# A change to a kernel

A Trainium2 kernel in raw Bass. Each change is traced through the code before it is run; then its result is given, and at the end why.

## The inputs

From the reference program:

~~~python
kernel_name = 'mk_seq_postln_d1_jaxref_r8_7ab0b0'
_drawn_inputs = setup_inputs
def setup_inputs(seed: int=0):
    np.random.seed(seed)
    _w = jnp.asarray
    def _L0_attn_setup():
        import jax, jax.numpy as jnp
        import numpy as np
        import math
        HIDDEN = 128
        HEADS = 16
        HEAD = HIDDEN // HEADS
        B, N = (2, 256)
        NEG_INF = -10000.0
        key = jax.random.key(seed)
        k1, k2, k3, k4, k5 = jax.random.split(key, 5)
        s = 1.0 / math.sqrt(HIDDEN)
        return {'encodings': jax.random.normal(k1, (B, N, HIDDEN), dtype=jnp.float32), 'attn_w': jax.random.uniform(k2, (3 * HIDDEN, HIDDEN), minval=-s, maxval=s, dtype=jnp.float32), 'attn_b': jax.random.uniform(k3, (3 * HIDDEN,), minval=-s, maxval=s, dtype=jnp.float32), 'out_w': jax.random.uniform(k4, (HIDDEN, HIDDEN), minval=-s, maxval=s, dtype=jnp.float32), 'out_b': jax.random.uniform(k5, (HIDDEN,), minval=-s, maxval=s, dtype=jnp.float32)}
    _L0_attn_in = _L0_attn_setup()
    def _L0_ffn_setup():
        import jax, jax.numpy as jnp
        import numpy as np
        INT8_MAX = 127.0
        def _absmax_scale(x, axes):
            amax = jnp.max(jnp.abs(x), axis=axes, keepdims=True)
            return jnp.maximum(amax, 1e-12) / INT8_MAX
        key = jax.random.key(seed)
        k1, k2 = jax.random.split(key)
        lhs = jax.random.normal(k1, (4, 1024, 128), dtype=jnp.float32)
        rhs = jax.random.normal(k2, (128, 128), dtype=jnp.float32)
        return {'lhs': lhs, 'rhs': rhs}
    _L0_ffn_in = _L0_ffn_setup()
    _d = {'L0_attn_encodings': _L0_attn_in['encodings'], 'L0_attn_attn_w': _L0_attn_in['attn_w'], 'L0_attn_attn_b': _L0_attn_in['attn_b'], 'L0_attn_out_w': _L0_attn_in['out_w'], 'L0_attn_out_b': _L0_attn_in['out_b'], 'L0_ffn_rhs': _L0_ffn_in['rhs']}
    _x0 = _d['L0_attn_encodings']
    _d['L0_attn_encodings'] = jax.random.normal(jax.random.fold_in(jax.random.key(seed), 1), (16, 256, 128), dtype=_x0.dtype)
    del _x0
    return _d
def setup_inputs(seed=0):
    import zlib
    import numpy as np
    out = dict(_drawn_inputs(seed))
    spreads = {}
    factors = {}
    for name, (base, spread) in spreads.items():
        noise = np.random.default_rng([zlib.crc32(name.encode()), seed]).standard_normal(out[name].shape)
        drawn = base * np.exp(spread * noise) if base else spread * noise
        out[name] = jnp.asarray(drawn.astype(out[name].dtype))
    for name, factor in factors.items():
        out[name] = (out[name] * factor).astype(out[name].dtype)
    return out
~~~

## The kernel

This version passes the check below. Parts that the changes do not touch are left out, as marked.

~~~python
import concourse.bass as bass
from concourse import mybir
from contextlib import ExitStack
F32 = mybir.dt.float32
BF16 = mybir.dt.bfloat16
ACT = mybir.ActivationFunctionType
ALU = mybir.AluOpType
AX = mybir.AxisListType
NBATCH, TOK, DIM = 16, 256, 128
HEADS, HD = 16, 8
PAIRS = HEADS // 2
TILES = TOK // 128
KB = 64
PARTS = 3
PRODUCTS = ((0, 0), (2, 0), (0, 1), (0, 2), (1, 0), (1, 1))
NPROD, ROWS = len(PRODUCTS), 2 * HD
FIRST_LOADS, READS, WRITES = 3 * NPROD, NPROD, 2 * PARTS
K_PLANE = ROWS * PAIRS * 2 * TOK
LAST_ROW, SHIFT_ROW = NPROD * ROWS, 124
DEPTH = SHIFT_ROW + 4
FIRST_WARM, SECOND_WARM = 4, 8
QK_RING, XT_RING, RING = 4, 4, 3
SCALE = float(HD) ** -0.5
MASKED = -1e30
MAGIC = 12582912.0
INT8_MAX = 127.0
EPS = 1e-5
FULL, ENDS, THIRD = 0, 1, 2
UNITS = [(kind, 4 * g + o) for g in range(2) for kind, o in ((FULL, 0), (FULL, 2), (ENDS, 0), (ENDS, 2), (THIRD, 0))]
NU = len(UNITS)
LEAD = 6
def pieces(u):
    kind, p0 = UNITS[u]
    if kind == FULL:
        return [(p0 + j, 0, TOK * j) for j in range(2)]
    if kind == ENDS:
        return [(p0 + j, blk, TOK * j + at) for j in range(2) for blk, at in ((1, 0), (3, 3 * KB))]
    return [(p0 + j, 2, 2 * KB * j) for j in range(4)]
PV_GROUPS = [(u, u + 1) for u in range(0, NU, 2)]
NPV = len(PV_GROUPS)
PV_OF_UNIT = {u: n for n, us in enumerate(PV_GROUPS) for u in us}
ACT_BANKS, DVE_BANKS = 4, 3
ACT_EXTRAS = {1: [("v", 1), ("zq", -3)], 3: [("q", 4)], 5: [("k", 4)], 7: [("heads", -1)]}
DVE_EXTRAS = {4: [("ffn", -3)], 5: [("pv", -1), ("shift", 1)], 9: [("out", -1)]}
def real(b):
    return 0 <= b < NBATCH
def every_phase():
    return range(-4, NBATCH + 3)
def phases(phase, before={}):
    for b in every_phase():
        if b in before:
            before[b]()
        phase(b)
def max_unit(b, u):
    ahead, unit = divmod(u + LEAD, NU)
    return b + 1 + ahead, unit
def ring_places(unit_of, extras):
    names = []
    for b in every_phase():
        for u in range(NU):
            names.append(unit_of(b, u))
            names += [(what, b + ahead) for what, ahead in extras.get(u, ())]
    return {name: place for place, name in enumerate(n for n in names if real(n[1]))}
ACT_AT = ring_places(lambda b, u: ("exp", b, u), ACT_EXTRAS)
DVE_AT = ring_places(lambda b, u: ("max", *max_unit(b, u)), DVE_EXTRAS)
def build_program(nc, x, xt, wqkv_t, bqkv, wo_t, bo, rhs_t, out):
    ctx = ExitStack()
    with ctx:
        def sb(name, shape, dt=F32):
            return ctx.enter_context(nc.sbuf_tensor(name, shape, dt))
        def ps(name, shape, dt=F32):
            return ctx.enter_context(nc.psum_tensor(name, shape, dt))
        def sem(name):
            return ctx.enter_context(nc.semaphore(name))
# ... lines 75 to 94 left out
        warm = sb("warm", [128, 512], BF16)
        table_taken = sb("table_taken", [128, 1])
        shift_on = sb("shift_on", [128, 2, TOK], BF16)
# ... lines 98 to 100 left out
        qk_rest = sb("qk_rest", [128, 2, TOK])
        qk_parts = [sb(f"qk_parts{i}", [128, PARTS, 2, TOK], BF16) for i in range(2)]
        part = [[qk_parts[i][:, n, :, :] for n in range(PARTS)] for i in range(2)]
        q_move = [sb(f"q_move{i}", [128, PAIRS, TOK], BF16) for i in range(QK_RING)]
        k_stat = [sb(f"k_stat{i}", [128, PAIRS, 2, TOK], BF16) for i in range(QK_RING)]
        v_stat = [sb(f"v_stat{i}", [128, 4, PAIRS, 32]) for i in range(RING)]
        part_max = sb("part_max", [128, 3, PAIRS, 10])
# ... lines 108 to 112 left out
        heads = sb("heads", [128, TILES, DIM])
# ... lines 114 to 123 left out
        stats = [sb(f"stats{n}", [128, TILES, 6]) for n in range(2)]
        moments = [sb(f"moments{n}", [128, TILES, 2]) for n in range(2)]
        rstd = [sb(f"rstd{n}", [128, 3, TILES]) for n in range(2)]
        q_image = [nc.dram_tensor(f"q_image{i}", (PARTS, ROWS, PAIRS * TOK), BF16, kind="Internal").ap()
                   for i in range(QK_RING)]
        k_image = [nc.dram_tensor(f"k_image{i}", (PARTS * K_PLANE + 2 * TOK,), BF16, kind="Internal").ap()
                   for i in range(QK_RING)]
# ... lines 131 to 137 left out
        pool_setup = sem("pool_setup")
        dve_setup = sem("dve_setup")
        pe_setup = sem("pe_setup")
        rows_set = sem("rows_set")
# ... lines 142 to 145 left out
        k0_cast = sem("k0_cast")
        first_loaded = sem("first_loaded")
        warm_zeroed = sem("warm_zeroed")
        warmed = sem("warmed")
        ones_loaded = sem("ones_loaded")
        rows_copied = [sem(f"rows_copied{i}") for i in range(QK_RING)]
        x_loaded = [sem(f"x_loaded{i}") for i in range(RING)]
        xt_loaded = [sem(f"xt_loaded{i}") for i in range(XT_RING)]
        image_written = [sem(f"image_written{i}") for i in range(QK_RING)]
        image_zeroed = [sem(f"image_zeroed{i}") for i in range(QK_RING)]
        qk_loaded = [sem(f"qk_loaded{i}") for i in range(QK_RING)]
# ... lines 157 to 163 left out
        def signal(name, n=1):
            s = sem(name)
            per[name] = n
            return name, s
# ... lines 168 to 183 left out
        o_made = signal("o_made", 2)
        def wait(eng, sig, b, n=None):
            if real(b):
                eng.wait_ge(sig[1], per[sig[0]] * b + (per[sig[0]] if n is None else n))
        def wait_ring(eng, sems, b, each, n=1):
            if real(b):
                eng.wait_ge(sems[b % len(sems)], 16 * (each * (b // len(sems)) + n))
        def split_of(b):
            return first_split if b == 0 else qk_split
        def wait_split(eng, b, n):
            if real(b):
                eng.wait_ge(split_of(b), n + 4 * max(b - 1, 0))
        def wait_written(eng, b):
            if real(b) and b > 0:
                eng.wait_ge(image_written[b % QK_RING], 16 * WRITES * (b // QK_RING + (b % QK_RING > 0)))
        def wait_loaded(eng, b):
            if b == 0:
                eng.wait_ge(first_loaded, 16 * FIRST_LOADS)
            elif real(b):
                eng.wait_ge(qk_loaded[b % QK_RING], 16 * READS * (b // QK_RING + (b % QK_RING > 0)))
        def place_first(eng, product, heads):
            q_part, k_part = PRODUCTS[product]
            row = ROWS * product
            if heads is None:
                eng.dma_start(q_move[0][row:row + ROWS, :, :], qk_parts[0][:, q_part, 0, :]).then_inc(first_loaded, 16)
                return
            for s in heads:
                eng.dma_start(k_stat[0][row + HD * s:row + HD * s + HD, :, s, :],
                              qk_parts[0][64 * s:64 * s + 64, k_part, 1, :]).then_inc(first_loaded, 16)
        def wait_place(eng, semaphore, at, name):
            if real(name[1]):
                eng.wait_ge(semaphore, at[name] + 1)
        POOL_FIRST = 13
        DVE_SETUP = 10
        block = ctx.enter_context(nc.Block())
        @block.sync
        def _(sp):
            def zero_image(i):
                whole = k_image[i][0:PARTS * K_PLANE].rearrange("(r a q) -> r a q", r=128, q=512)
                sp.dma_start(whole, warm[:, :].unsqueeze(1).to_broadcast([128, PARTS * K_PLANE // (128 * 512), 512])).then_inc(image_zeroed[i], 16)
            sp.dma_start(xt_in[0][:, :], xt[0]).then_inc(xt_loaded[0], 16)
            sp.dma_start(bias[:, :], bqkv.rearrange("(p x) w -> x p w", p=PAIRS)).then_inc(bias_in, 16)
            sp.dma_start(xt_in[1][:, :], xt[1]).then_inc(xt_loaded[1], 16)
            sp.wait_ge(warm_zeroed, 1)
            zero_image(1)
            sp.dma_start(wo[:, :], wo_t).then_inc(wo_in, 16)
            sp.dma_start(bo_all[:, :], bo.rearrange("(a n) -> a n", a=1).to_broadcast([128, DIM])).then_inc(wo_in, 16)
            sp.dma_start(bias_in_order[:, :], bqkv).then_inc(bias2_in, 16)
            sp.dma_start(rhst[:, :], rhs_t).then_inc(rhs_in, 16)
            for b in range(2, XT_RING):
                sp.dma_start(xt_in[b][:, :], xt[b]).then_inc(xt_loaded[b], 16)
            def load_xt(b):
                if not real(b) or b < XT_RING:
                    return
                wait_place(sp, act_emptied, ACT_AT, ("v", b - XT_RING))
                sp.dma_start(xt_in[b % XT_RING][:, :], xt[b]).then_inc(xt_loaded[b % XT_RING], 16)
            def load_x(b):
                if not real(b):
                    return
                wait(sp, xb_made, b - RING)
                sp.dma_start(x_in[b % RING][:, :, :],
                             x[b].rearrange("(t p) d -> p t d", p=128)).then_inc(x_loaded[b % RING], 16)
            def write_image(b, n):
                if not real(b) or b == 0:
                    return
                if n == 0:
                    wait_split(sp, b, 1)
                    wait_loaded(sp, b - QK_RING)
                    if b <= QK_RING:
                        sp.wait_ge(image_zeroed[b % QK_RING], 16)
                else:
                    wait_split(sp, b, 2 + n)
                k = k_image[b % QK_RING][n * K_PLANE:(n + 1) * K_PLANE + 2 * TOK].rearrange("(s e) -> s e", s=2)
                k = k[:, 0:K_PLANE // 2].rearrange("s (x q) -> s x q", q=2 * TOK)[:, :, 0:TOK]
                sp.dma_start(q_image[b % QK_RING][n].rearrange("x (p q) -> (x p) q", p=PAIRS),
                             qk_parts[b % 2][:, n, 0, :]).then_inc(image_written[b % QK_RING], 16)
                sp.dma_start(k, qk_parts[b % 2][:, n, 1, :]).then_inc(image_written[b % QK_RING], 16)
            def two_of(planes, parts):
                a, b = parts
                if a == b:
                    return planes[a].unsqueeze(0).to_broadcast([2, ROWS, planes.shape[-1]])
                return planes[a:b + 1:b - a]
            def read_image(b):
                if not real(b) or b == 0:
                    return
                wait_written(sp, b)
                wait_place(sp, act_filled, ACT_AT, ("exp", b - QK_RING, NU - 1))
                slot = b % QK_RING
                k = k_image[slot][0:PARTS * K_PLANE].rearrange("(n x q) -> n x q", n=PARTS, x=ROWS)
                for product in range(0, NPROD, 2):
                    rows = slice(ROWS * product, ROWS * (product + 2))
                    q_two, k_two = zip(*PRODUCTS[product:product + 2])
                    sp.dma_start(q_move[slot][rows, :, :], two_of(q_image[slot], q_two)).then_inc(qk_loaded[slot], 16)
                    sp.dma_start(k_stat[slot][rows, :, :, :], two_of(k, k_two)).then_inc(qk_loaded[slot], 16)
            def load_shift(b):
                if not real(b):
                    return
                wait_place(sp, dve_emptied, DVE_AT, ("shift", b))
                wait_place(sp, act_filled, ACT_AT, ("exp", b - QK_RING, NU - 1))
                for part in range(2):
                    row = SHIFT_ROW + 2 * part
                    sp.dma_start(q_move[b % QK_RING][row:row + 2, :, :].rearrange("s p (c q) -> s (p c) q", q=32),
                                 shift[:, part, :]).then_inc(shift_loaded, 16)
            def store(b):
                if not real(b):
                    return
                wait(sp, o_made, b)
                sp.dma_start(out[b].rearrange("(t p) d -> p t d", p=128), o[:, :, :]).then_inc(stored, 16)
            def set_shift_rows():
                sp.wait_ge(pool_setup, POOL_FIRST)
                sp.wait_ge(rows_set, 1)
                sp.dma_start(k_stat[0][SHIFT_ROW:DEPTH, :, :, :],
                             shift_on[SHIFT_ROW:DEPTH, :, :].unsqueeze(1).to_broadcast([4, PAIRS, 2, TOK])).then_inc(ones_loaded, 16)
            def copy_rows(i):
                if i == 1:
                    sp.wait_ge(ones_loaded, 16)
                sp.dma_start(q_move[i][LAST_ROW:SHIFT_ROW, :, :], q_move[0][LAST_ROW:SHIFT_ROW, :, :]).then_inc(rows_copied[i], 16)
                sp.dma_start(k_stat[i][LAST_ROW:DEPTH, :, :, :], k_stat[0][LAST_ROW:DEPTH, :, :, :]).then_inc(rows_copied[i], 16)
            def place_first_queries():
                sp.wait_ge(pool_setup, 1)
                sp.wait_ge(q0_cast, 1)
                for product in (0, 2, 3):
                    place_first(sp, product, None)
                wait_split(sp, 0, 3)
                for product in (4, 5):
                    place_first(sp, product, None)
                wait_split(sp, 0, 4)
                place_first(sp, 1, None)
                sp.wait_ge(rows_set, 1)
                place_first(sp, 3, range(2))
            def phase(b):
                if b == -3:
                    place_first_queries()
                    set_shift_rows()
                    zero_image(2)
                    zero_image(3)
                if b == -1:
                    load_shift(0)
                write_image(b + 3, 2)
                load_xt(b + 5)
                read_image(b + 3)
                if b in (-2, -1, 0):
                    copy_rows(b + 3)
                if b >= 0:
                    load_shift(b + 1)
                load_x(b)
                write_image(b + 4, 0)
                write_image(b + 4, 1)
                if b == -1:
                    zero_image(0)
                store(b - 3)
# ... lines 335 to 337 left out
        def _(pool):
            done = [0]
            def step(ins):
                done[0] += 1
                ins.then_inc(pool_setup, 1)
                pool.wait_ge(pool_setup, done[0])
            step(pool.memset(q_move[0][:, :, :].bitcast(F32), 0.0))
            step(pool.memset(ident[:, :], 0.0))
            step(pool.memset(identb[:, :], 0.0))
            step(pool.memset(causal[:, :], MASKED))
# ... lines 348 to 357 left out
            for row in (SHIFT_ROW, SHIFT_ROW + 2):
                step(pool.affine_select(out=shift_on[:, :, :], in_=shift_on[:, :, :], compare_op=ALU.not_equal, fill=1.0,
                                        base=-row, pattern=[[-1, 2], [0, TOK]], channel_multiplier=1))
            assert done[0] == POOL_FIRST, done[0]
            def split(b, last):
                if not real(b) or b == 0:
                    return
                first, second, third = part[b % 2]
                if not last:
                    wait_place(pool, act_emptied, ACT_AT, ("k", b))
                    wait_written(pool, b - 2)
                    if b == 2:
                        wait_loaded(pool, 0)
                    pool.tensor_copy(first, qk_f[:, :, :]).then_inc(split_of(b), 1)
                    wait_split(pool, b, 1)
                    wait_split(pool, b - 1, 4)
                    pool.tensor_tensor(qk_rest[:, :, :], qk_f[:, :, :], first,
                                       ALU.subtract).then_inc(split_of(b), 1)
                else:
                    wait_split(pool, b, 3)
                    pool.tensor_tensor(third, qk_rest[:, :, :], second,
                                       ALU.subtract).then_inc(split_of(b), 1)
            def add_bias(b):
                if not real(b):
                    return
                wait_ring(pool, x_loaded, b, 1)
                wait_place(pool, dve_emptied, DVE_AT, ("out", b - 1))
                pool.tensor_tensor(xb[:, :, :], x_in[b % RING][:, :, :],
                                   bo_sum[:, :].unsqueeze(1).to_broadcast([128, TILES, DIM]),
                                   ALU.add).then_inc(xb_made[1], 1)
            def norm_factors(b, n, have, made):
                if not real(b):
                    return
                t, m = rstd[n], moments[n]
                wait(pool, have, b)
                pool.tensor_scalar(t[:, 0, :], m[:, :, 1], EPS, 1.0, ALU.add, ALU.mult).then_inc(made[1], 1)
                wait(pool, made, b, 1)
                pool.tensor_tensor(t[:, 0, :], t[:, 0, :], minus_half[:, :], ALU.pow).then_inc(made[1], 1)
                wait(pool, made, b, 2)
                pool.tensor_tensor(t[:, 1, :], m[:, :, 0], t[:, 0, :], ALU.mult).then_inc(made[1], 1)
                wait(pool, made, b, 3)
                pool.tensor_scalar(t[:, 1, :], t[:, 1, :], -1.0, 0.0, ALU.mult, ALU.add).then_inc(made[1], 1)
            def add_residual(b):
                if not real(b):
                    return
                wait_place(pool, dve_emptied, DVE_AT, ("ffn", b))
                wait(pool, o_made, b - 1)
                pool.tensor_tensor(r[:, :, :], ffn[:, :, :], z[b % RING][:, :, :], ALU.add).then_inc(r_made[1], 1)
            def norm2(b):
                if not real(b):
                    return
                wait(pool, rstd2_made, b)
                if real(b - 1):
                    pool.wait_ge(stored, 16 * b)
                for t in range(TILES):
                    pool.tensor_scalar(o[:, t, :], r[:, t, :], rstd[1][:, 0, t:t + 1], rstd[1][:, 1, t:t + 1],
                                       ALU.mult, ALU.add).then_inc(o_made[1], 1)
            def sum_stands():
                pool.wait_ge(dve_setup, DVE_SETUP)
            def phase(b):
                split(b + 3, True)
                norm_factors(b - 2, 0, y_stats, rstd_made)
                add_bias(b - 1)
                add_residual(b - 3)
                split(b + 4, False)
                norm_factors(b - 3, 1, r_stats, rstd2_made)
                norm2(b - 3)
            phases(phase, {1: sum_stands})
        @block.scalar
        def _(act):
            def exponentials(b, u):
                if not real(b):
                    return
                at = ACT_AT["exp", b, u]
                wait(act, pv_done, b - 1, PV_OF_UNIT[u] + 1)
                act.wait_ge(act_filled, at + 1)
                act.activation(probs[u][:, :], act_bank[at % ACT_BANKS][:, :], ACT.Exp,
                               scale=SCALE).then_inc(act_emptied, 1)
            def qk_from_psum(b, w):
# ... lines 437 to 443 left out
                if w == 1:
                    src, dst = src.rearrange("c (b k) -> c b k", b=4), dst.rearrange("c (k b) -> c b k", b=4)
                act.activation(dst, src, ACT.Identity, bias=bias[:, w:w + 1]).then_inc(act_emptied, 1)
            def v_from_psum(b):
                if not real(b):
# ... lines 449 to 457 left out
            def pv_from_psum(b):
                if not real(b):
                    return
                wait(act, pv_done, b)
                wait_place(act, dve_filled, DVE_AT, ("pv", b - 1))
                act.activation(heads_t[:, :, :], pv_bank[:, :, :], ACT.Copy).then_inc(pv_out[1], 1)
            def heads_from_psum(b):
                if not real(b):
                    return
                at = ACT_AT["heads", b]
                wait_place(act, dve_filled, DVE_AT, ("out", b - 1))
                act.wait_ge(act_filled, at + 1)
                act.activation(heads_d[:, :], act_bank[at % ACT_BANKS][:, 0:TOK], ACT.Copy).then_inc(act_emptied, 1)
# ... lines 471 to 478 left out
            def round_z(b):
                if not real(b):
                    return
                wait(act, zscale_made, b)
                wait_place(act, act_filled, ACT_AT, ("zq", b - 1))
                for t in range(TILES):
                    act.activation(zq[:, t, :], z[b % RING][:, t, :], ACT.Copy, bias=MAGIC,
                                   scale=zscale[:, 2, t:t + 1]).then_inc(zq_made[1], 1)
            def zq_from_psum(b):
                if not real(b):
                    return
                at = ACT_AT["zq", b]
                wait_place(act, dve_filled, DVE_AT, ("ffn", b - 1))
                act.wait_ge(act_filled, at + 1)
                act.activation(zq_t[:, :], act_bank[at % ACT_BANKS][:, 0:TOK], ACT.Copy,
                               bias=-MAGIC).then_inc(act_emptied, 1)
            def zeros(out, cols):
                src = warm[:, :].bitcast(F32).unsqueeze(1).to_broadcast([128, cols // 256, 256])
                return act.activation(out.rearrange("r (a c) -> r a c", c=256), src, ACT.Copy)
            def first_qk():
                at = ACT_AT["q", 0]
                act.wait_ge(act_filled, at + 1)
                q = act_bank[at % ACT_BANKS][:, 0:TOK]
                act.activation(part[0][0][:, 0, :], q, ACT.Identity, bias=bias[:, 0:1]).then_inc(q0_cast, 1)
                act.activation(qk_f[:, 0, :], q, ACT.Identity, bias=bias[:, 0:1]).then_inc(act_emptied, 1)
                act.wait_ge(rows_set, 1)
                act.wait_ge(k0_cast, 1)
                for product in (0, 1, 4):
                    place_first(act, product, range(2))
                wait_split(act, 0, 3)
                for product in (2, 5):
                    place_first(act, product, range(2))
                wait_split(act, 0, 1)
                zeros(v_stat[0][:, :, :, :].rearrange("r b p i -> r (b p i)"), 1024).then_inc(act_emptied, 1)
            def later_rows():
                for i in range(1, RING):
                    last = zeros(v_stat[i][:, :, :, :].rearrange("r b p i -> r (b p i)"), 1024)
                last.then_inc(act_setup, 1)
                act.wait_ge(act_setup, 1)
                for i in range(RING):
                    for s in range(2):
                        half = slice(64 * s, 64 * s + 64)
                        at = 16 * s + HD
                        act.activation(v_stat[i][half, :, :, at:at + 1],
                                       warm[half, 0:32].rearrange("r (b p i) -> r b p i", b=4, i=1), ACT.Copy, bias=1.0)
            act.dma_start(wqkv[:, :, :], wqkv_t).then_inc(w_in, 16)
            act.wait_ge(warm_zeroed, 1)
            act.activation(table_taken[:, :], warm[:, 0:1], ACT.Exp).then_inc(warmed, 1)
            act.wait_ge(w_in, 16)
            act.activation(wqk[:, 0, :].rearrange("c (x p) -> c x p", p=PAIRS),
                           wqkv[:, 0, :].rearrange("c (p x) -> c x p", p=PAIRS), ACT.Copy).then_inc(wqk_ordered, 1)
            act.wait_ge(bias_in, 16)
            first_qk()
            def phase(b):
                for u in range(NU):
                    exponentials(b, u)
                    if u == 1:
                        pv_from_psum(b - 1)
                        v_from_psum(b + 1)
                        zq_from_psum(b - 3)
                    if u == 3 and b > -4:
                        qk_from_psum(b + 4, 0)
                    if u == 4:
                        norm1(b - 2)
                    if u == 5 and b > -4:
                        qk_from_psum(b + 4, 1)
                    if u == 7:
                        heads_from_psum(b - 1)
                    if u == 8:
                        round_z(b - 2)
            phases(phase, {-1: later_rows})
        @block.vector
        def _(dve):
            def step(ins, n):
                ins.then_inc(dve_setup, 1)
                dve.wait_ge(dve_setup, n)
            dve.memset(warm[:, :].bitcast(F32), 0.0).then_inc(warm_zeroed, 1)
            dve.memset(k_stat[0][:, :, :, :].bitcast(F32), 0.0).then_inc(rows_set, 1)
            dve.memset(part_max[:, :, :, :], MASKED).then_inc(rows_set, 1)
            dve.wait_ge(rows_set, 2)
            dve.wait_ge(w_in, 16)
            dve.tensor_copy(wqk[:, 1, :].rearrange("c (x p) -> c x p", p=PAIRS),
                            wqkv[:, 1, :].rearrange("c (p x) -> c x p", p=PAIRS)).then_inc(wqk_ordered, 1)
            def rhs_scales():
                dve.wait_ge(pool_setup, 10)
                dve.wait_ge(bias2_in, 16)
                step(dve.tensor_scalar(bv_all[:, :], ones[:, :], bias_in_order[:, 2:3], None, ALU.mult), 1)
# ... lines 566 to 569 left out
            def set_up():
                step(dve.tensor_scalar(rhs_int[:, :], rhst[:, :], rcol[:, 2:3], MAGIC, ALU.mult, ALU.add), 5)
                step(dve.tensor_scalar(rhs_tq[:, :], rhs_int[:, :], MAGIC, None, ALU.subtract), 6)
                step(dve.tensor_scalar(rhs_diag[:, :], ident[:, :], rcol[:, 1:2], None, ALU.mult), 7)
            def set_up_sums():
                dve.wait_ge(pe_setup, 2)
                dve.wait_ge(wo_in, 32)
                step(dve.tensor_tensor(bo_sum[:, :], pv_bank[:, 0, 0:DIM], bo_all[:, :], ALU.add), 8)
                step(dve.tensor_copy(rhs_scale[:, :], pv_bank[:, 0, DIM:2 * DIM]), 9)
                dve.wait_ge(pe_setup, 3)
                dve.tensor_copy(rhs_q[:, :], pv_bank[:, 1, 0:64].bitcast(BF16)).then_inc(dve_setup, 1)
# ... lines 581 to 603 left out
            def second_part(b):
                if real(b):
                    wait_split(dve, b, 2)
                    dve.tensor_copy(part[b % 2][1], qk_rest[:, :, :]).then_inc(split_of(b), 1)
# ... lines 608 to 697 left out
            def phase(b):
                if b == -3:
                    second_part(1)
                for u in range(NU):
                    maxima(*max_unit(b, u))
                    if u == 1:
                        first_sum(b - 2, 2)
                    if u == 3:
                        join_maxima(b + 1)
                    if u == 4:
                        scale_ffn(b - 3)
                    if u == 5:
                        normalise(b - 1, 0)
                        make_shift(b + 1, 0)
                        normalise(b - 1, 1)
                        make_shift(b + 1, 1)
                        make_shift(b + 1, 2)
                        if b == -1:
                            rhs_scales()
                            set_up()
                    if u == 6:
                        scales(b - 2, 0)
                        second_stats(b - 3, 0)
                    if u == 7:
                        scales(b - 2, 1)
                        second_stats(b - 3, 1)
                        scales(b - 2, 2)
                    if u == 8 and b > -3:
                        second_part(b + 4)
                    if u == 9:
                        first_sum(b - 1, 0)
                        first_sum(b - 1, 1)
                        if b == -1:
                            set_up_sums()
            def split_first():
                at = ACT_AT["k", 0]
                dve.wait_ge(bias_in, 16)
                dve.wait_ge(act_filled, at + 1)
                k = act_bank[at % ACT_BANKS][:, 0:TOK].rearrange("c (b k) -> c b k", b=4)
                k_first = part[0][0][:, 1, :].rearrange("c (k b) -> c b k", b=4)
                k_rest = qk_rest[:, 1, :].rearrange("c (k b) -> c b k", b=4)
                dve.tensor_scalar(k_first, k, bias[:, 1:2], None, ALU.add).then_inc(k0_cast, 1)
                dve.wait_ge(k0_cast, 1)
                dve.scalar_tensor_tensor(out=k_rest, in0=k, scalar=bias[:, 1:2], in1=k_first, op0=ALU.add,
                                         op1=ALU.subtract).then_inc(first_split, 1)
                wait_place(dve, act_emptied, ACT_AT, ("q", 0))
                dve.tensor_tensor(qk_rest[:, 0, :], qk_f[:, 0, :], part[0][0][:, 0, :],
                                  ALU.subtract).then_inc(first_split, 1)
                second_part(0)
                wait_split(dve, 0, 3)
                dve.tensor_tensor(part[0][2], qk_rest[:, :, :], part[0][1],
                                  ALU.subtract).then_inc(first_split, 1)
            split_first()
            phases(phase)
        @block.tensor
        def _(pe):
            def act_ring(name):
                at = ACT_AT[name]
                if at >= ACT_BANKS:
                    pe.wait_ge(act_emptied, at + 1 - ACT_BANKS)
                return act_bank[at % ACT_BANKS]
            def dve_ring(name):
                at = DVE_AT[name]
                if at >= DVE_BANKS:
                    pe.wait_ge(dve_emptied, at + 1 - DVE_BANKS)
                return dve_bank[at % DVE_BANKS]
            def scores(b, u, bank, rows):
                kind, p0 = UNITS[u]
                for p, blk, at in pieces(u):
                    keys = k_stat[b % QK_RING][0:rows, p, :, :].rearrange("r s (k b) -> r (s k) b", b=4)[:, :, blk]
                    pe.matmul(bank[:, at:at + TOK - blk * KB], keys, q_move[b % QK_RING][0:rows, p, blk * KB:TOK],
                              start=(at == 0), stop=False, skip_group_check=True)
                columns = bank[:, :].rearrange("k (p n q) -> k p n q", p=2, q=KB)[:, :, 0:(1, 4, 4)[kind]:(1, 3, 2)[kind], :]
                return pe.matmul(columns, identb[:, :],
                                 causal[:, :].unsqueeze(1).unsqueeze(1).to_broadcast([128, 2, 1 if kind == FULL else 2, KB]),
                                 start=False, stop=True, skip_group_check=True)
            def scores_for_max(b, u):
                if not real(b):
                    return
                if u == 0:
                    if b == 0:
                        pe.wait_ge(pool_setup, 10)
                    wait_loaded(pe, b)
                    if 0 < b < QK_RING:
                        pe.wait_ge(rows_copied[b], 32)
                scores(b, u, dve_ring(("max", b, u)), SHIFT_ROW).then_inc(dve_filled, 1)
            def scores_for_exp(b, u):
                if not real(b):
                    return
                if u == 0:
                    if b == 0:
                        warm_up(SECOND_WARM)
                        pe.wait_ge(ones_loaded, 16)
                    pe.wait_ge(shift_loaded, 32 * (b + 1))
                scores(b, u, act_ring(("exp", b, u)), DEPTH).then_inc(act_filled, 1)
            def pv(b, n):
                if not real(b):
                    return
                us = PV_GROUPS[n]
                if n == 0:
                    wait(pe, pv_out, b - 1)
                    wait_place(pe, act_emptied, ACT_AT, ("v", b))
                wait_place(pe, act_emptied, ACT_AT, ("exp", b, us[-1]))
                for u in us:
                    for p, blk, at in pieces(u):
                        col = 32 * (p % 4)
                        last = pe.matmul(pv_bank[col:col + 32, p // 4, blk * KB:TOK], v_stat[b % RING][:, blk, p, :],
                                         probs[u][:, at:at + TOK - blk * KB], start=(n == 0), stop=(blk == 2),
                                         skip_group_check=True)
                last.then_inc(pv_done[1], 1)
            def turn_maxima(b):
                if not real(b):
# ... lines 810 to 887 left out
            def warm_up(n):
                pe.wait_ge(warm_zeroed, 1)
                for _ in range(n):
                    last = pe.matmul(pv_bank[:, :, :], warm[:, 0:128], warm[:, :], start=True, stop=True)
                last.then_inc(warmed, 1)
            def phase(b):
                if b < -1:
                    project_qk(b + 4, 0)
                    project_qk(b + 4, 1)
                for u in range(NU):
                    scores_for_max(*max_unit(b, u))
                    scores_for_exp(b, u)
                    if u == 1:
                        pv(b - 1, 4)
                        project_v(b + 1)
                        turn_zq(b - 3)
                    if u == 3:
                        if b >= -1:
                            project_qk(b + 4, 0)
                        pv(b, 0)
                    if u == 4:
                        feed_forward(b - 3)
                    if u == 5:
                        turn_pv(b - 1)
                        turn_maxima(b + 1)
                        if b >= -1:
                            project_qk(b + 4, 1)
                        pv(b, 1)
                        if b == NBATCH:
                            warm_up(4)
                    if u == 7:
                        turn_heads(b - 1)
                        pv(b, 2)
                        if b == NBATCH:
                            warm_up(2)
                    if u == 9:
                        if b == -1:
                            setup()
                        project_out(b - 1)
                        pv(b, 3)
# ... lines 928 to 931 left out
def kernel(L0_attn_encodings, L0_attn_attn_w, L0_attn_attn_b, L0_attn_out_w, L0_attn_out_b, L0_ffn_rhs):
# ... lines 933 to 948 left out
    args = [nc.dram_tensor(n, a.shape, mybir.dt.from_np(a.dtype), kind="ExternalInput").ap() for n, a in arrays.items()]
    out = nc.dram_tensor("out_dram", (NBATCH, TOK, DIM), F32, kind="ExternalOutput").ap()
# ... lines 951 to 954 left out
~~~

## The check

Each version is built for the chip and then run in the instruction-level simulator with its race detector on. The run must end, and the outputs must be finite and agree with the reference within bounds. A version can fail by a data race, a semaphore race, a deadlock, NaN or inf, wrong values, a read of memory that it has not written, or a refusal by the build. The simulator fills memory that was never written with NaN and refuses most reads of bytes that still belong to an earlier tile. The race detector takes semaphore waits and drains, with what follows from them, as order. Queue order serves between TensorE's matmuls and transposes, except in the row-tile case below; on another engine it does not order a compute instruction's write after an earlier compute instruction's read, whatever the distance. It also counts as data races, when nothing orders them, two engines on one PSUM bank and 32-partition quadrant, reads included; two matmuls from different row tiles of one tiling mode into one bank and quadrant; and two Pool instructions in which different Q7 cores both read or both write the same 16 partitions, the cores being counted from each operand's start partition. A wait on an engine's compute instruction covers its earlier compute instructions. Most reads of SBUF or PSUM bytes last written under another tensor's name are refused, padding included.

## Change 1, to the kernel above

~~~diff
--- before.py
+++ after.py
@@ -14,11 +14,13 @@
 PARTS = 3
 PRODUCTS = ((0, 0), (2, 0), (0, 1), (0, 2), (1, 0), (1, 1))
 NPROD, ROWS = len(PRODUCTS), 2 * HD
-FIRST_LOADS, READS, WRITES = 3 * NPROD, NPROD, 2 * PARTS
-K_PLANE = ROWS * PAIRS * 2 * TOK
+FIRST_LOADS, READS, WRITES = 2 * NPROD, NPROD, 2 * PARTS
+PAD = 32
+Q_PAIR, K_PAIR = TOK + PAD, 2 * TOK + PAD
+K_PLANE = ROWS * PAIRS * K_PAIR
 LAST_ROW, SHIFT_ROW = NPROD * ROWS, 124
 DEPTH = SHIFT_ROW + 4
-FIRST_WARM, SECOND_WARM = 4, 8
+FIRST_WARM = 4
 QK_RING, XT_RING, RING = 4, 4, 3
 SCALE = float(HD) ** -0.5
 MASKED = -1e30
@@ -101,6 +103,7 @@
         qk_rest = sb("qk_rest", [128, 2, TOK])
         qk_parts = [sb(f"qk_parts{i}", [128, PARTS, 2, TOK], BF16) for i in range(2)]
         part = [[qk_parts[i][:, n, :, :] for n in range(PARTS)] for i in range(2)]
+        k_apart = sb("k_apart", [128, PARTS, 2, TOK], BF16)
         q_move = [sb(f"q_move{i}", [128, PAIRS, TOK], BF16) for i in range(QK_RING)]
         k_stat = [sb(f"k_stat{i}", [128, PAIRS, 2, TOK], BF16) for i in range(QK_RING)]
         v_stat = [sb(f"v_stat{i}", [128, 4, PAIRS, 32]) for i in range(RING)]
@@ -124,7 +127,7 @@
         stats = [sb(f"stats{n}", [128, TILES, 6]) for n in range(2)]
         moments = [sb(f"moments{n}", [128, TILES, 2]) for n in range(2)]
         rstd = [sb(f"rstd{n}", [128, 3, TILES]) for n in range(2)]
-        q_image = [nc.dram_tensor(f"q_image{i}", (PARTS, ROWS, PAIRS * TOK), BF16, kind="Internal").ap()
+        q_image = [nc.dram_tensor(f"q_image{i}", (PARTS, ROWS * PAIRS, Q_PAIR), BF16, kind="Internal").ap()
                    for i in range(QK_RING)]
         k_image = [nc.dram_tensor(f"k_image{i}", (PARTS * K_PLANE + 2 * TOK,), BF16, kind="Internal").ap()
                    for i in range(QK_RING)]
@@ -147,8 +150,8 @@
         first_loaded = sem("first_loaded")
         warm_zeroed = sem("warm_zeroed")
         warmed = sem("warmed")
-        ones_loaded = sem("ones_loaded")
-        rows_copied = [sem(f"rows_copied{i}") for i in range(QK_RING)]
+        k_apart_made = sem("k_apart_made")
+        rows_stand = [sem(f"rows_stand{i}") for i in range(QK_RING)]
         x_loaded = [sem(f"x_loaded{i}") for i in range(RING)]
         xt_loaded = [sem(f"xt_loaded{i}") for i in range(XT_RING)]
         image_written = [sem(f"image_written{i}") for i in range(QK_RING)]
@@ -201,31 +204,27 @@
                 eng.wait_ge(first_loaded, 16 * FIRST_LOADS)
             elif real(b):
                 eng.wait_ge(qk_loaded[b % QK_RING], 16 * READS * (b // QK_RING + (b % QK_RING > 0)))
-        def place_first(eng, product, heads):
+        def shift_rows(i):
+            out = k_stat[i][LAST_ROW:128, :, :, :].bitcast(F32)
+            return out, shift_on[LAST_ROW:128, :, :].bitcast(F32).unsqueeze(1).to_broadcast([128 - LAST_ROW, PAIRS, 2, TOK // 2])
+        def place_first(eng, product, w):
             q_part, k_part = PRODUCTS[product]
             row = ROWS * product
-            if heads is None:
+            if w == 0:
                 eng.dma_start(q_move[0][row:row + ROWS, :, :], qk_parts[0][:, q_part, 0, :]).then_inc(first_loaded, 16)
-                return
-            for s in heads:
-                eng.dma_start(k_stat[0][row + HD * s:row + HD * s + HD, :, s, :],
-                              qk_parts[0][64 * s:64 * s + 64, k_part, 1, :]).then_inc(first_loaded, 16)
+            else:
+                eng.dma_start(k_stat[0][row:row + ROWS, :, :, :], k_apart[:, k_part, :, :]).then_inc(first_loaded, 16)
         def wait_place(eng, semaphore, at, name):
             if real(name[1]):
                 eng.wait_ge(semaphore, at[name] + 1)
-        POOL_FIRST = 13
+        POOL_FIRST = 14
         DVE_SETUP = 10
         block = ctx.enter_context(nc.Block())
         @block.sync
         def _(sp):
-            def zero_image(i):
-                whole = k_image[i][0:PARTS * K_PLANE].rearrange("(r a q) -> r a q", r=128, q=512)
-                sp.dma_start(whole, warm[:, :].unsqueeze(1).to_broadcast([128, PARTS * K_PLANE // (128 * 512), 512])).then_inc(image_zeroed[i], 16)
             sp.dma_start(xt_in[0][:, :], xt[0]).then_inc(xt_loaded[0], 16)
             sp.dma_start(bias[:, :], bqkv.rearrange("(p x) w -> x p w", p=PAIRS)).then_inc(bias_in, 16)
             sp.dma_start(xt_in[1][:, :], xt[1]).then_inc(xt_loaded[1], 16)
-            sp.wait_ge(warm_zeroed, 1)
-            zero_image(1)
             sp.dma_start(wo[:, :], wo_t).then_inc(wo_in, 16)
             sp.dma_start(bo_all[:, :], bo.rearrange("(a n) -> a n", a=1).to_broadcast([128, DIM])).then_inc(wo_in, 16)
             sp.dma_start(bias_in_order[:, :], bqkv).then_inc(bias2_in, 16)
@@ -243,6 +242,9 @@
                 wait(sp, xb_made, b - RING)
                 sp.dma_start(x_in[b % RING][:, :, :],
                              x[b].rearrange("(t p) d -> p t d", p=128)).then_inc(x_loaded[b % RING], 16)
+            def zero_image(i):
+                blocks = k_image[i][0:PARTS * K_PLANE].rearrange("(r a q) -> r a q", r=128, q=K_PAIR)[:, :, 0:2 * TOK]
+                sp.dma_start(blocks, warm[:, :].unsqueeze(1).to_broadcast([128, PARTS, 2 * TOK])).then_inc(image_zeroed[i], 16)
             def write_image(b, n):
                 if not real(b) or b == 0:
                     return
@@ -253,28 +255,29 @@
                         sp.wait_ge(image_zeroed[b % QK_RING], 16)
                 else:
                     wait_split(sp, b, 2 + n)
-                k = k_image[b % QK_RING][n * K_PLANE:(n + 1) * K_PLANE + 2 * TOK].rearrange("(s e) -> s e", s=2)
-                k = k[:, 0:K_PLANE // 2].rearrange("s (x q) -> s x q", q=2 * TOK)[:, :, 0:TOK]
-                sp.dma_start(q_image[b % QK_RING][n].rearrange("x (p q) -> (x p) q", p=PAIRS),
+                half = K_PLANE // 2
+                k = k_image[b % QK_RING][n * K_PLANE:n * K_PLANE + 2 * (half + TOK)].rearrange("(s e) -> s e", s=2)
+                k = k[:, 0:half].rearrange("s (x q) -> s x q", q=K_PAIR)[:, :, 0:TOK]
+                sp.dma_start(q_image[b % QK_RING][n, :, 0:TOK],
                              qk_parts[b % 2][:, n, 0, :]).then_inc(image_written[b % QK_RING], 16)
                 sp.dma_start(k, qk_parts[b % 2][:, n, 1, :]).then_inc(image_written[b % QK_RING], 16)
-            def two_of(planes, parts):
+            def two_of(planes, parts, size):
                 a, b = parts
                 if a == b:
-                    return planes[a].unsqueeze(0).to_broadcast([2, ROWS, planes.shape[-1]])
-                return planes[a:b + 1:b - a]
+                    return planes[a, :, 0:size].unsqueeze(0).to_broadcast([2, ROWS * PAIRS, size])
+                return planes[a:b + 1:b - a, :, 0:size]
             def read_image(b):
                 if not real(b) or b == 0:
                     return
                 wait_written(sp, b)
                 wait_place(sp, act_filled, ACT_AT, ("exp", b - QK_RING, NU - 1))
                 slot = b % QK_RING
-                k = k_image[slot][0:PARTS * K_PLANE].rearrange("(n x q) -> n x q", n=PARTS, x=ROWS)
+                k = k_image[slot][0:PARTS * K_PLANE].rearrange("(n x q) -> n x q", n=PARTS, q=K_PAIR)
                 for product in range(0, NPROD, 2):
                     rows = slice(ROWS * product, ROWS * (product + 2))
                     q_two, k_two = zip(*PRODUCTS[product:product + 2])
-                    sp.dma_start(q_move[slot][rows, :, :], two_of(q_image[slot], q_two)).then_inc(qk_loaded[slot], 16)
-                    sp.dma_start(k_stat[slot][rows, :, :, :], two_of(k, k_two)).then_inc(qk_loaded[slot], 16)
+                    sp.dma_start(q_move[slot][rows, :, :], two_of(q_image[slot], q_two, TOK)).then_inc(qk_loaded[slot], 16)
+                    sp.dma_start(k_stat[slot][rows, :, :, :], two_of(k, k_two, 2 * TOK)).then_inc(qk_loaded[slot], 16)
             def load_shift(b):
                 if not real(b):
                     return
@@ -289,44 +292,31 @@
                     return
                 wait(sp, o_made, b)
                 sp.dma_start(out[b].rearrange("(t p) d -> p t d", p=128), o[:, :, :]).then_inc(stored, 16)
-            def set_shift_rows():
-                sp.wait_ge(pool_setup, POOL_FIRST)
-                sp.wait_ge(rows_set, 1)
-                sp.dma_start(k_stat[0][SHIFT_ROW:DEPTH, :, :, :],
-                             shift_on[SHIFT_ROW:DEPTH, :, :].unsqueeze(1).to_broadcast([4, PAIRS, 2, TOK])).then_inc(ones_loaded, 16)
-            def copy_rows(i):
-                if i == 1:
-                    sp.wait_ge(ones_loaded, 16)
-                sp.dma_start(q_move[i][LAST_ROW:SHIFT_ROW, :, :], q_move[0][LAST_ROW:SHIFT_ROW, :, :]).then_inc(rows_copied[i], 16)
-                sp.dma_start(k_stat[i][LAST_ROW:DEPTH, :, :, :], k_stat[0][LAST_ROW:DEPTH, :, :, :]).then_inc(rows_copied[i], 16)
-            def place_first_queries():
-                sp.wait_ge(pool_setup, 1)
+            def place_first_batch():
                 sp.wait_ge(q0_cast, 1)
                 for product in (0, 2, 3):
-                    place_first(sp, product, None)
+                    place_first(sp, product, 0)
                 wait_split(sp, 0, 3)
                 for product in (4, 5):
-                    place_first(sp, product, None)
+                    place_first(sp, product, 0)
                 wait_split(sp, 0, 4)
-                place_first(sp, 1, None)
-                sp.wait_ge(rows_set, 1)
-                place_first(sp, 3, range(2))
+                place_first(sp, 1, 0)
+                sp.wait_ge(k_apart_made, 6)
+                place_first(sp, 3, 1)
             def phase(b):
                 if b == -3:
-                    place_first_queries()
-                    set_shift_rows()
-                    zero_image(2)
-                    zero_image(3)
-                if b == -1:
-                    load_shift(0)
+                    place_first_batch()
+                    zero_image(1)
                 write_image(b + 3, 2)
+                if b < 0:
+                    load_shift(b + 1)
+                read_image(b + 3)
                 load_xt(b + 5)
-                read_image(b + 3)
-                if b in (-2, -1, 0):
-                    copy_rows(b + 3)
                 if b >= 0:
                     load_shift(b + 1)
                 load_x(b)
+                if b in (-2, -1):
+                    zero_image(b + 4)
                 write_image(b + 4, 0)
                 write_image(b + 4, 1)
                 if b == -1:
@@ -341,7 +331,7 @@
                 done[0] += 1
                 ins.then_inc(pool_setup, 1)
                 pool.wait_ge(pool_setup, done[0])
-            step(pool.memset(q_move[0][:, :, :].bitcast(F32), 0.0))
+            step(pool.memset(q_move[0][LAST_ROW:128, :, :].bitcast(F32), 0.0))
             step(pool.memset(ident[:, :], 0.0))
             step(pool.memset(identb[:, :], 0.0))
             step(pool.memset(causal[:, :], MASKED))
@@ -358,7 +348,17 @@
             for row in (SHIFT_ROW, SHIFT_ROW + 2):
                 step(pool.affine_select(out=shift_on[:, :, :], in_=shift_on[:, :, :], compare_op=ALU.not_equal, fill=1.0,
                                         base=-row, pattern=[[-1, 2], [0, TOK]], channel_multiplier=1))
+            step(pool.memset(k_apart[:, :, :, :].bitcast(F32), 0.0))
             assert done[0] == POOL_FIRST, done[0]
+            def set_k_apart():
+                for n in range(PARTS):
+                    if n == 0:
+                        pool.wait_ge(k0_cast, 1)
+                    else:
+                        wait_split(pool, 0, 2 + n)
+                    for s in range(2):
+                        half = slice(64 * s, 64 * s + 64)
+                        pool.tensor_copy(k_apart[half, n, s, :], part[0][n][half, 1, :]).then_inc(k_apart_made, 1)
             def split(b, last):
                 if not real(b) or b == 0:
                     return
@@ -493,7 +493,8 @@
                 act.activation(zq_t[:, :], act_bank[at % ACT_BANKS][:, 0:TOK], ACT.Copy,
                                bias=-MAGIC).then_inc(act_emptied, 1)
             def zeros(out, cols):
-                src = warm[:, :].bitcast(F32).unsqueeze(1).to_broadcast([128, cols // 256, 256])
+                rows = out.shape[0]
+                src = warm[128 - rows:128, :].bitcast(F32).unsqueeze(1).to_broadcast([rows, cols // 256, 256])
                 return act.activation(out.rearrange("r (a c) -> r a c", c=256), src, ACT.Copy)
             def first_qk():
                 at = ACT_AT["q", 0]
@@ -501,16 +502,21 @@
                 q = act_bank[at % ACT_BANKS][:, 0:TOK]
                 act.activation(part[0][0][:, 0, :], q, ACT.Identity, bias=bias[:, 0:1]).then_inc(q0_cast, 1)
                 act.activation(qk_f[:, 0, :], q, ACT.Identity, bias=bias[:, 0:1]).then_inc(act_emptied, 1)
-                act.wait_ge(rows_set, 1)
-                act.wait_ge(k0_cast, 1)
+                act.wait_ge(k_apart_made, 2)
                 for product in (0, 1, 4):
-                    place_first(act, product, range(2))
-                wait_split(act, 0, 3)
+                    place_first(act, product, 1)
+                act.wait_ge(k_apart_made, 4)
                 for product in (2, 5):
-                    place_first(act, product, range(2))
+                    place_first(act, product, 1)
                 wait_split(act, 0, 1)
                 zeros(v_stat[0][:, :, :, :].rearrange("r b p i -> r (b p i)"), 1024).then_inc(act_emptied, 1)
+            def clear_queries(i):
+                last = zeros(q_move[i][LAST_ROW:128, :, :].rearrange("r p q -> r (p q)").bitcast(F32), 1024)
+                last.then_inc(rows_stand[i], 1)
             def later_rows():
+                for i in (2, 3):
+                    clear_queries(i)
+                    act.activation(*shift_rows(i), ACT.Copy).then_inc(rows_stand[i], 1)
                 for i in range(1, RING):
                     last = zeros(v_stat[i][:, :, :, :].rearrange("r b p i -> r (b p i)"), 1024)
                 last.then_inc(act_setup, 1)
@@ -546,16 +552,14 @@
                         heads_from_psum(b - 1)
                     if u == 8:
                         round_z(b - 2)
-            phases(phase, {-1: later_rows})
+            phases(phase, {-2: lambda: clear_queries(1), -1: later_rows})
         @block.vector
         def _(dve):
             def step(ins, n):
                 ins.then_inc(dve_setup, 1)
                 dve.wait_ge(dve_setup, n)
             dve.memset(warm[:, :].bitcast(F32), 0.0).then_inc(warm_zeroed, 1)
-            dve.memset(k_stat[0][:, :, :, :].bitcast(F32), 0.0).then_inc(rows_set, 1)
-            dve.memset(part_max[:, :, :, :], MASKED).then_inc(rows_set, 1)
-            dve.wait_ge(rows_set, 2)
+            dve.memset(part_max[:, :, :, :], MASKED)
             dve.wait_ge(w_in, 16)
             dve.tensor_copy(wqk[:, 1, :].rearrange("c (x p) -> c x p", p=PAIRS),
                             wqkv[:, 1, :].rearrange("c (p x) -> c x p", p=PAIRS)).then_inc(wqk_ordered, 1)
@@ -747,6 +751,9 @@
                 wait_split(dve, 0, 3)
                 dve.tensor_tensor(part[0][2], qk_rest[:, :, :], part[0][1],
                                   ALU.subtract).then_inc(first_split, 1)
+                dve.wait_ge(pool_setup, POOL_FIRST - 1)
+                for i in range(2):
+                    dve.tensor_copy(*shift_rows(i)).then_inc(rows_stand[i], 1)
             split_first()
             phases(phase)
         @block.tensor
@@ -778,16 +785,13 @@
                     if b == 0:
                         pe.wait_ge(pool_setup, 10)
                     wait_loaded(pe, b)
-                    if 0 < b < QK_RING:
-                        pe.wait_ge(rows_copied[b], 32)
+                    if b < QK_RING:
+                        pe.wait_ge(rows_stand[b], 1 if b == 0 else 2)
                 scores(b, u, dve_ring(("max", b, u)), SHIFT_ROW).then_inc(dve_filled, 1)
             def scores_for_exp(b, u):
                 if not real(b):
                     return
                 if u == 0:
-                    if b == 0:
-                        warm_up(SECOND_WARM)
-                        pe.wait_ge(ones_loaded, 16)
                     pe.wait_ge(shift_loaded, 32 * (b + 1))
                 scores(b, u, act_ring(("exp", b, u)), DEPTH).then_inc(act_filled, 1)
             def pv(b, n):
~~~

### Trace

1. The hunks, in order.
- Constants: FIRST_LOADS goes from 18 to 12. PAD, Q_PAIR = 288 and K_PAIR = 544 are new, K_PLANE = 16·8·544 = 69632, and SECOND_WARM is gone.
- A new SBUF tensor `k_apart` [128,3,2,256] BF16.
- `q_image` becomes (3, 128, 288).
- Semaphores `ones_loaded` and `rows_copied` become `k_apart_made` and `rows_stand[i]`.
- `shift_rows` is new; `place_first` takes `w` and loads keys from `k_apart`. POOL_FIRST becomes 14.
- SP: `zero_image` moves and is padded, as are the `write_image`, `two_of` and `read_image` views. `set_shift_rows` and `copy_rows` go. `place_first_batch` waits `k_apart_made` 6. The phase order is changed.
- Pool: the `q_move[0]` memset shrinks to rows 96–127, a `k_apart` memset step is added, and `set_k_apart` is defined.
- ACT: `zeros` accepts fewer rows, `first_qk` waits on `k_apart_made`, and `clear_queries` is new.
- DVE: the `k_stat[0]` memset and the `rows_set` waits go; `shift_rows(0)` and `shift_rows(1)` copies are added.
- PE: waits `rows_stand`; the second warm-up and the `ones_loaded` wait go.

2. Image geometry. `zero_image` covers 3·69632 = 208896 elements as r=128, q=544, so a=3, and takes 512 of each 544. The source is broadcast to [128,3,512], so the counts agree. In `write_image`, half = 34816 and each s row is 35072 long. Cut to 34816 with q=544, it gives x=64. Head 1 starts at 35072 = half + 256, the second 256 columns of plane row 64. For n=2 the slice ends at 3·69632 + 512, the tensor's exact size. `read_image` gives [2,128,512], 131072 elements, against 32·8·2·256 = 131072. The pads are never read. The `q` side is 2·128·256 against 32·8·256, both 65536. This closes.

3. `shift_rows`. LAST_ROW = 96, so the slice is 32 partitions starting at 96. Bitcast gives `k_stat` [32,8,2,128], and `shift_on` [32,2,128] is broadcast to the same shape. `shift_on` was already read whole by `affine_select`, so its bytes exist, although its memset stands among left-out lines. DVE waits `POOL_FIRST - 1` = 13. The old total was 13 with the two selects last, and the `k_apart` memset is step 14, so 13 still covers both selects. The ACT copies for i=2,3 come in `later_rows`. They read `shift_on` too, but how ACT is ordered behind those selects depends on the batch 0 chain and is not needed for what follows.

4. DVE: `dve.memset(part_max[:, :, :, :], MASKED)` lost its increment and wait. Could `maxima` or `join_maxima` (bodies left out) touch `part_max` before it lands? `split_first` runs before the phases. Its `k_first` instruction increments `k0_cast` and DVE waits `dve.wait_ge(k0_cast, 1)`; a wait on a later DVE instruction covers the memset. Ordered.

5. `rows_stand` counts. Slot 0 gets one from DVE and PE waits 1. Slot 1 gets one from DVE and one from `clear_queries(1)`, and PE waits 2. Slots 2 and 3 get two each from ACT, waits 2. Both increments are needed each time, so no wait is met by the wrong one. `q_move[0]` rows 96–127 come from Pool step 1, and PE's `pool_setup` 10 covers that.

6. `zeros` with 32 rows reads `warm[96:128]` as F32 [32,256], broadcast to [32,4,256], 1024 columns. `q_move` rows hold 8·256 BF16 = 1024 F32. Input and output have the same shape. Closed.

7. `first_loaded`: SP places q for 0,2,3,4,5,1 (six) and k for 3 (one); ACT places k for 0,1,4,2,5 (five). Twelve in all, and FIRST_LOADS = 2·6 = 12. The count matches if every one is issued.

8. Are they issued? ACT reaches `act.wait_ge(k_apart_made, 2)` in `first_qk()`, which is called before `phases`. SP reaches `sp.wait_ge(k_apart_made, 6)` at b = -3. The only increment is in Pool:
`pool.tensor_copy(k_apart[half, n, s, :], part[0][n][half, 1, :]).then_inc(k_apart_made, 1)`, inside `def set_k_apart():`. Run once it would give 3·2 = 6, matching both waits.

9. Who calls `set_k_apart`? The Pool body after the definition is `split`, `add_bias`, `norm_factors`, `add_residual`, `norm2`, `sum_stands`, `phase` and `phases(phase, {1: sum_stands})`, all printed. The new `phase` is unchanged: `split(b + 3, True)` through `norm2(b - 3)`. The hook dictionary names only `sum_stands`. The hunk at 358 adds exactly ten lines: one memset step and nine lines of the function. The following hunk is headed -493 +493, in ACT, so nothing was added between. Left-out lines existed before the change and cannot contain the new name. The function is defined and never called.

10. Following it: `k_apart_made` stays 0. ACT issues the two casts of q, then stops at the wait for 2. It never issues `zeros(v_stat[0]...)` with its `act_emptied` increment, nor the key placements. SP issues the six query placements once the splits are made, then stops at 6. `first_loaded` reaches at most 16·6 = 96 of 192, so PE's `wait_loaded(pe, 0)` never passes. Pool stops in `split(1, False)` on an `act_emptied` place ACT never reaches. DVE stops when `maxima` needs scores PE never made; that body is left out, but ACT's and SP's waits alone already prevent the end.

11. Could something fail earlier? New operands up to the stop: the Pool memset of `q_move[0]` rows 96–127 and of `k_apart` (F32 bitcast of an even count), and the DVE `shift_rows` copies into rows 96–127 while SP's DMAs write `q_move` rows 0–95. No two touch the same bytes. SP's q placements read `part[0]` query columns after `q0_cast` and `wait_split` 3 and 4. The old whole-tensor memset before them is gone, and rows 96–127 are disjoint. `k_apart` takes 3·2·256·2 = 3072 bytes per partition; the whole total cannot be formed here.

12. Weighing. Shapes, views and counts are consistent, and no race is visible before the stop. The missing call is certain on every schedule: two engines wait on a semaphore with no incrementing instruction in the program. The forecast is a deadlock, met first at ACT's `k_apart_made` wait, whether the build or the simulator finds it.

Verdict before the run: it deadlocks (chance of passing: 2 in 100).

### Result

The version deadlocked.

~~~text
DeadlockException: Deadlock detected!
simulate(): machine quiescent with 22 timeline(s) still parked — deadlock:
  core 0 I-1073: parked on SemWait { wait: SyncWait { sync_type: semaphore, id: 116, ant_name: Some("k_apart_made"), wait_mode: sem_ge_imm, wait_value: Some(2), wait_reg: None }, receive_overhead_ns: 4 }
  core 0 I-1987: parked on SemWait { wait: SyncWait { sync_type: semaphore, id: 151, ant_name: Some("qk_split"), wait_mode: sem_ge_imm, wait_value: Some(2), wait_reg: None }, receive_overhead_ns: 7 }
  core 0 I-3138: parked on SemWait { wait: SyncWait { sync_type: semaphore, id: 143, ant_name: Some("act_emptied"), wait_mode: sem_ge_imm, wait_value: Some(2), wait_reg: None }, receive_overhead_ns: 29 }
[cut]
~~~

## Trying a fix

Steps 8 to 10 found this: `k_apart_made` parked at 2 is ACT in `first_qk`, and `set_k_apart` is never called. `qk_split` at 2 is DVE in `second_part(1)`; `act_emptied` at 2 is likely PE reusing the bank of `("k", 0)`. The message is cut after three.

~~~diff
--- before.py
+++ after.py
@@ -360,4 +360,5 @@
                         half = slice(64 * s, 64 * s + 64)
                         pool.tensor_copy(k_apart[half, n, s, :], part[0][n][half, 1, :]).then_inc(k_apart_made, 1)
+                pool.wait_ge(k_apart_made, 2 * PARTS)
             def split(b, last):
                 if not real(b) or b == 0:
@@ -423,5 +424,5 @@
                 norm_factors(b - 3, 1, r_stats, rstd2_made)
                 norm2(b - 3)
-            phases(phase, {1: sum_stands})
+            phases(phase, {-3: set_k_apart, 1: sum_stands})
         @block.scalar
         def _(act):
~~~

Six copies now meet the waits for 2, 4 and 6, before `split(1, False)`. They need only `k0_cast` and `first_split`, which DVE reaches without `k_apart`. The copies of partitions 64 to 127 start at 64, so other Q7 cores serve them than in whole-tensor instructions; the added wait for 6 orders them before `split`. Left-out lines and races behind the deadlock remain the risk, a modest one. Chance of passing: 83 in 100.

The patched version passed the check.

The run confirms that the call lets the waits for 2, 4 and 6 pass, and the check found no second fault behind the deadlock; the patched version was not run on a chip. The call cures the fault. Whether the added wait for 6 is needed on its own is not proven, since no run tested it alone. The reading of `act_emptied` as PE's rests on the left-out `project_qk`.

## Why change 1 failed

A wait for at least a count can pass only if executed instructions supply that count, and a Python function that is not called emits none. The rule comes from the code, and the message confirms it. Before the change the key placements waited on `rows_set` and `k0_cast`, whose increments stood in code that ran. A chip would hang too; the Trainium skill's page on debugging hangs lists unsatisfiable semaphore waits as a usual cause.

The trace in hindsight. Steps 8 and 9 decided it. Step 10 is false in "DVE stops when `maxima` needs scores PE never made". At b = -3, `second_part(1)` comes before the loop of `maxima`, whose earlier calls are for unreal batches; it waits for `qk_split` 2. The left-out body was not needed: the printed DVE `phase` and `max_unit` show this. In the same step PE's `wait_loaded(pe, 0)` indeed never passes, but PE likely parks sooner, at `act_emptied` 2. The patched version passed with the padded views and `rows_stand` counts unchanged, so the check finds no fault in them.

To carry over. When a change puts a semaphore's increments into a helper function, find the line that calls the helper and total the increments that the program emits against every wait on that semaphore.
